# A change to a kernel

A Trainium2 kernel in raw Bass. Each change is traced through the code before it is run; then its result is given, and at the end why.

## The inputs

From the reference program:

~~~python
kernel_name = 'mk_seq_preln_d4_jaxref_r8_8ac91a'
~~~

The reference program's inputs, by name, type and shape:

~~~text
L0_attn_x: float32 [1, 2048, 128]
L0_attn_ln1_g: float32 [128]
L0_attn_ln1_b: float32 [128]
L0_attn_in_proj_w: float32 [128, 512]
L0_attn_conv_w: float32 [256, 1, 4]
L0_attn_conv_b: float32 [256]
L0_attn_x_proj_w: float32 [256, 40]
L0_attn_dt_proj_w: float32 [8, 256]
L0_attn_dt_proj_b: float32 [256]
L0_attn_A_log: float32 [256, 16]
L0_attn_D: float32 [256]
L0_attn_out_proj_w: float32 [256, 128]
L0_attn_ln2_g: float32 [128]
L0_attn_ln2_b: float32 [128]
L0_attn_ffn_w1: float32 [128, 512]
L0_attn_ffn_b1: float32 [512]
L0_attn_ffn_w2: float32 [512, 128]
L0_attn_ffn_b2: float32 [128]
L0_ffn_gate_w: float32 [128, 8]
L0_ffn_gate_b: float32 [8]
L0_ffn_w1: float32 [8, 128, 512]
L0_ffn_b1: float32 [8, 512]
L0_ffn_w2: float32 [8, 512, 128]
L0_ffn_b2: float32 [8, 128]
L1_attn_Wq: float32 [128, 128]
L1_attn_bq: float32 [128]
L1_attn_Wk: float32 [128, 128]
L1_attn_bk: float32 [128]
L1_attn_Wv: float32 [128, 128]
L1_attn_bv: float32 [128]
L1_attn_gamma: float32 [1]
L1_ffn_router_w: float32 [8, 128]
L1_ffn_w_gate: float32 [8, 128, 512]
L1_ffn_w_up: float32 [8, 128, 512]
L1_ffn_w_down: float32 [8, 512, 128]
L2_attn_Wq: float32 [128, 128]
L2_attn_bq: float32 [128]
L2_attn_Wk: float32 [128, 128]
L2_attn_bk: float32 [128]
L2_attn_Wv: float32 [128, 128]
L2_attn_bv: float32 [128]
L2_attn_Wo: float32 [128, 128]
L2_attn_bo: float32 [128]
L2_ffn_gate_w: float32 [128, 8]
L2_ffn_gate_b: float32 [8]
L2_ffn_w1: float32 [8, 128, 128]
L2_ffn_b1: float32 [8, 128]
L2_ffn_w2: float32 [8, 128, 128]
L2_ffn_b2: float32 [8, 128]
L2_ffn_w3: float32 [8, 128, 128]
L2_ffn_b3: float32 [8, 128]
L3_attn_w_qkv: float32 [128, 384]
L3_attn_w_o: float32 [128, 128]
L3_ffn_w1_w: float32 [512, 128]
L3_ffn_w1_s: float32 [512]
L3_ffn_w2_w: float32 [512, 128]
L3_ffn_w2_s: float32 [512]
L3_ffn_h1_w: float32 [512, 512]
L3_ffn_h1_s: float32 [512]
L3_ffn_h2_w: float32 [512, 512]
L3_ffn_h2_s: float32 [512]
L3_ffn_w3_w: float32 [128, 512]
L3_ffn_w3_s: float32 [128]
~~~

## The kernel

This version passes the check below. Parts that the changes do not touch are left out, as marked.

~~~python
from collections import namedtuple
from contextlib import ExitStack, contextmanager
import concourse.bass as bass
from concourse import mybir
F32 = mybir.dt.float32
BF16 = mybir.dt.bfloat16
U32 = mybir.dt.uint32
ALU = mybir.AluOpType
ACT = mybir.ActivationFunctionType
AX = mybir.AxisListType
ENGINE = mybir.EngineType
EVERY_ENGINE = [ENGINE.PE, ENGINE.Activation, ENGINE.Pool, ENGINE.DVE, ENGINE.SP]
# ... lines 13 to 19 left out
class Core:
    def __init__(self, nc, ctx, t):
        self.nc, self.ctx, self.t = nc, ctx, t
        self.N = t["x"].shape[0]
        self.T = self.N // P
        self.C = self.T // CT
        self.E = t["moe0_gate_w"].shape[1]
        self.L = 0
        self.bank = [ctx.enter_context(nc.psum_tensor(f"bank{i}", [P, 512], F32)) for i in range(8)]
        self.X = self.sb("X", [P, self.T, P])
# ... lines 30 to 32 left out
        self.stats = self.sb("stats", [P, self.T, 6])
# ... lines 34 to 48 left out
        self.ln_xn = self.sem("ln_xn")
        self.ln_tr = self.sem("ln_tr")
        self.ln_ev = self.sem("ln_ev")
        ROWS = (self.E * self.T + self.E) * P
# ... lines 53 to 60 left out
        self.slots = {n: nc.dram_tensor(f"{n}_slots", [ROWS, self.ROW], F32).ap() for n in ("moe0", "moe1")}
# ... lines 62 to 67 left out
    def fill(self, sp):
        sp.wait_ge(self.made_blank, 1)
        E, REGION = self.E, self.REGION
        for n in ("moe0", "moe1"):
            for e in range(E):
                rows = self.slots[n][e * REGION:(e + 1) * REGION].rearrange("(b p) r -> p b r", p=P)
                sp.dma_start(rows, self.blank[:, e, None, :].to_broadcast([P, REGION // P, self.ROW])).then_inc(self.filled, 16)
            rows = self.slots[n][E * REGION:].rearrange("(b p) r -> p b r", p=P)
            sp.dma_start(rows, self.blank[:, E:2 * E, :]).then_inc(self.filled, 16)
    def sb(self, name, shape, dt=F32, ctx=None):
        return (ctx or self.ctx).enter_context(self.nc.sbuf_tensor(name, shape, dt))
    def sem(self, name):
        handle = self.nc.alloc_semaphore(name=name)
        self.part_sems.append(handle)
        return handle
# ... lines 83 to 89 left out
class Norm:
    def __init__(self, k, sweeps, to=None):
        self.k, self.sweeps, self.L0, self.Q0 = k, sweeps, k.L, k.Q
# ... lines 93 to 98 left out
    def stats(self, dve, s):
        k, v, done, tiles = self.k, self.k.nc.vector, self.Q0 + s + 1, self.tiles(s)
        for i in tiles:
            last = v.bn_stats(k.stats[:, i, :], k.X[:, i, :])
        last.then_inc(k.ln_st, 1)
        k.wait_alone(dve, k.ln_st, done)
        for i in tiles:
            last = v.bn_aggr(k.meanvar[:, i, :], k.stats[:, i, :])
        last.then_inc(k.ln_mv, 1)
        dve.wait_ge(k.ln_mv, done)
        part = slice(tiles[0], tiles[-1] + 1)
        v.tensor_scalar(k.veps[:, part], k.meanvar[:, part, 1], EPS, None, ALU.add).then_inc(k.ln_ve, 1)
    def power(self, pool, s):
        k, tiles = self.k, self.tiles(s)
        part = slice(tiles[0], tiles[-1] + 1)
        pool.wait_ge(k.ln_ve, self.Q0 + s + 1)
        k.nc.gpsimd.tensor_tensor(k.rstd[:, part], k.veps[:, part], k.mhalf[:, part], ALU.pow).then_inc(k.ln_rs, 1)
    def rows(self, dve, c, keep=None):
        k, L = self.k, self.L0 + c
        dve.wait_ge(k.ln_rs, self.Q0 + self.sweep_of[c] + 1)
        if L >= 2 and keep is None:
            dve.wait_ge(k.ln_tr, L - 1)
        for i in range(CT):
            n = c * CT + i
            dst = k.xn[:, L % 2, i, :] if keep is None else keep[:, n, 0:P]
            last = k.nc.vector.tensor_scalar(dst, k.X[:, n, :], k.meanvar[:, n, 0:1],
                                             k.rstd[:, n:n + 1], ALU.subtract, ALU.mult)
        last.then_inc(k.ln_xn, 1)
    def turn(self, pe, c, bank, keep=None, behind=0):
        k, L = self.k, self.L0 + c
        pe.wait_ge(k.ln_xn, L + 1)
        if L > behind:
            pe.wait_ge(k.ln_ev, L - behind)
        for i in range(CT):
            src = k.xn[:, L % 2, i, :] if keep is None else keep[:, c * CT + i, 0:P]
            last = k.nc.tensor.transpose(bank[:, i * P:(i + 1) * P], src, k.ident[:])
        last.then_inc(k.ln_tr, 1)
    def take(self, act, c, bank):
        k = self.k
# ... lines 138 to 147 stand in the diff
        if (y, w) in self.TURNS:
            self.norm.turn(pe, self.TURNS[y, w], self.k.bank[6])
    def scalar_step(self, act, y, w):
        if (y, w) in self.TAKES:
            self.norm.take(act, self.TAKES[y, w], self.k.bank[6])
    def vector_step(self, dve, y, w):
        if (y, w) in self.STATS:
            dve.wait_ge(self.added, (self.STATS[y, w] + 1) * CT)
            self.norm.stats(dve, self.STATS[y, w])
        if (y, w) in self.ROWS:
            self.norm.rows(dve, self.ROWS[y, w])
    def pool_end(self, pool):
        for c in range(self.k.C - 1):
            self.norm.power(pool, c)
class Again:
    def __init__(self, k, X, to, sem):
        self.nc, self.C, self.L, self.Q, self.X, self.xnT = k.nc, k.C, 0, 0, X, to
        self.stats, self.meanvar, self.veps, self.rstd, self.mhalf = k.stats, k.meanvar, k.veps, k.rstd, k.mhalf
        self.xn, self.ident, self.passed, self.bank = k.xn, k.ident, k.passed, k.bank
        self.ln_st, self.ln_mv, self.ln_ve, self.ln_rs, self.ln_xn, self.ln_tr, self.ln_ev = (
            sem(n) for n in ("st", "mv", "ve", "rs", "xn", "tr", "ev"))
# ... lines 169 to 173 left out
    norm = Norm(a, tuple((c,) for c in range(chunks)))
# ... lines 175 to 194 left out
def mamba(k, r):
    nc, t, N, C, T = k.nc, k.t, k.N, k.C, k.T
# ... lines 197 to 199 left out
    R = t["dt_proj_w"].shape[0]
# ... lines 201 to 206 left out
    bank = k.bank
# ... lines 208 to 211 left out
    def wait(engine, sem, count):
        if count > 0:
            engine.wait_ge(sem, count)
    with tmp:
# ... lines 216 to 234 left out
        both = sb("both_norms", [P, T])
# ... lines 236 to 255 left out
        s_st, s_mv, s_ve, s_rs, s_xn, s_tr, s_tev, s_xo = (
            k.sem("m_" + n) for n in ("stats", "meanvar", "veps", "rstd", "xn", "turned", "xT", "xo"))
# ... lines 258 to 262 left out
        s_dtm, s_raw, s_abs, s_pos, s_exp, s_ln, s_A, s_dt, s_dtx, s_xb = (
# ... lines 264 to 327 left out
        def project_gpsimd(pool):
# ... lines 329 to 354 left out
            def add_bias(c):
                pool.wait_ge(s_xo, c + 1)
                xt = k.X[:, tiles_of(c), :]
# ... lines 358 to 376 left out
        def project_vector(dve):
            v = nc.vector
            def stats(c):
                dve.wait_ge(x_in[c], 16)
                for i in range(c * CT, (c + 1) * CT):
                    last = v.bn_stats(k.stats[:, i, :], k.X[:, i, :])
                last.then_inc(s_st, 1)
                dve.wait_ge(s_st, c + 1)
                for i in range(c * CT, (c + 1) * CT):
                    last = v.bn_aggr(k.meanvar[:, i, :], k.stats[:, i, :])
                last.then_inc(s_mv, 1)
# ... lines 388 to 457 left out
        def project_tensor(pe):
# ... lines 459 to 464 left out
            def turn(c):
                if c == 0:
                    pe.wait_ge(c_id, 1)
                pe.wait_ge(s_xn, c + 1)
                wait(pe, s_tev, c)
                for i in range(CT):
                    last = nc.tensor.transpose(bank[7][:, i * P:(i + 1) * P], k.xn[:, c % 2, i, :], k.ident[:])
                last.then_inc(s_tr, 1)
# ... lines 473 to 580 left out
        def scan_tensor(pe):
# ... lines 582 to 622 left out
            def turn(c):
                pe.wait_ge(f_xn, c + 1)
                if c == 0:
                    pe.wait_ge(q_dBx, U)
                wait(pe, f_tev, c)
                for i in range(CT):
                    last = nc.tensor.transpose(b_bank[:, i * P:(i + 1) * P], k.xn[:, c % 2, i, :], k.ident[:])
                last.then_inc(f_tr, 1)
# ... lines 631 to 741 left out
        def scan_vector(dve):
# ... lines 743 to 747 left out
            def residual(c):
                dve.wait_ge(o_mm, c + 1)
                xt = x1[:, tiles_of(c), :]
# ... lines 751 to 778 left out
            def stats(j):
                a, b = groups[j]
                dve.wait_ge(o_x1, b)
                for i in range(a * CT, b * CT):
                    last = v.bn_stats(k.stats[:, i, :], x1[:, i, :])
                last.then_inc(f_st, 1)
                dve.wait_ge(f_st, j + 1)
                for i in range(a * CT, b * CT):
                    last = v.bn_aggr(k.meanvar[:, i, :], k.stats[:, i, :])
                last.then_inc(f_mv, 1)
                dve.wait_ge(f_mv, j + 1)
                part = slice(a * CT, b * CT)
                v.tensor_scalar(k.veps[:, part], k.meanvar[:, part, 1], EPS, None, ALU.add).then_inc(f_ve, 1)
# ... lines 792 to 799 left out
            def add_x1(c):
                xt = k.X[:, tiles_of(c), :]
                v.tensor_tensor(xt, xt, x1[:, tiles_of(c), :], ALU.add).then_inc(f_x, 1)
            def add_ffn(c):
                dve.wait_ge(f_x, c + 1)
                dve.wait_ge(f_y, c + 1)
                xt = k.X[:, tiles_of(c), :]
# ... lines 807 to 834 left out
        def scan_gpsimd(pool):
# ... lines 836 to 849 left out
            def add_bias(c):
                pool.wait_ge(s_xo, c + 1)
                xt = k.X[:, tiles_of(c), :]
# ... lines 853 to 914 left out
        last = nc.vector.max(top[:, i, :], src[:, i, :])
# ... lines 916 to 918 left out
        last = nc.vector.max_index(ti[:, i, :], top[:, i, :], src[:, i, :])
# ... lines 920 to 922 left out
class Routing:
    def __init__(self, k, name, gated):
        t, C, T, E = k.t, k.C, k.T, k.E
# ... lines 926 to 930 left out
        sem = lambda n: k.sem(f"{name}_r_{n}")
# ... lines 932 to 938 left out
        self.here, self.before = sb("here", [P, C, E]), sb("before", [P, C + 1, E], BF16)
# ... lines 940 to 942 left out
        self.rows = [sb(f"rows{j}", [P, T, k.ROW]) for j in range(2)]
        self.g_w, self.g_mm, self.g_ex = sem("gate_w"), sem("gate_mm"), sem("gate_ex")
        self.s_st, self.s_mv, self.s_ve, self.s_rs, self.s_xn, self.s_tr, self.s_ev = (
            sem(n) for n in ("stats", "meanvar", "veps", "rstd", "rows", "turned", "xT"))
# ... lines 947 to 957 left out
    def of(self, c):
        return slice(c * CT, (c + 1) * CT)
# ... lines 960 to 971 left out
    def stats(self, dve, c):
        k, v, part = self.k, self.k.nc.vector, self.of(c)
        for i in range(c * CT, (c + 1) * CT):
            last = v.bn_stats(k.stats[:, i, :], k.X[:, i, :])
        last.then_inc(self.s_st, 1)
        dve.wait_ge(self.s_st, c + 1)
        for i in range(c * CT, (c + 1) * CT):
            last = v.bn_aggr(k.meanvar[:, i, :], k.stats[:, i, :])
        last.then_inc(self.s_mv, 1)
        dve.wait_ge(self.s_mv, c + 1)
        v.tensor_scalar(k.veps[:, part], k.meanvar[:, part, 1], EPS, None, ALU.add).then_inc(self.s_ve, 1)
    def power(self, pool, c):
        k, part = self.k, self.of(c)
        pool.wait_ge(self.s_ve, c + 1)
        k.nc.gpsimd.tensor_tensor(k.rstd[:, part], k.veps[:, part], k.mhalf[:, part], ALU.pow).then_inc(self.s_rs, 1)
# ... lines 987 to 993 left out
    def turn(self, pe, c):
        pe.wait_ge(self.s_xn, c + 1)
        if c == 2:
            pe.wait_ge(self.s_den, 2)
        elif c:
            pe.wait_ge(self.s_ev, (c + 1) // 2)
        for i in range(CT):
            last = self.k.nc.tensor.transpose(self.turn_bank(c)[:, i * P:(i + 1) * P], self.rows[0][:, c * CT + i, 0:P],
                                              self.k.ident[:])
        last.then_inc(self.s_tr, 1)
# ... lines 1004 to 1034 left out
    def exponentials(self, act, c):
        act.wait_ge(self.s_den, c + 1)
        self.k.nc.scalar.activation(self.ex[:, self.of(c)], self.den[:, self.of(c)], ACT.Exp).then_inc(self.g_ex, 1)
    def choose(self, dve, c):
        k, v, E, step, of = self.k, self.k.nc.vector, self.k.E, self.step, self.of
# ... lines 1040 to 1052 left out
        v.tensor_tensor(self.den[:, of(c)], self.top[:, of(c), 1], self.top[:, of(c), 0], ALU.subtract).then_inc(self.s_den, 1)
# ... lines 1054 to 1063 left out
    def slots_of(self, dve, c):
        k, v, E, step, of = self.k, self.k.nc.vector, self.k.E, self.step, self.of
# ... lines 1066 to 1068 left out
        v.reciprocal(share[0][:, of(c)], self.den[:, of(c)]).then_inc(self.s_share, 1)
# ... lines 1070 to 1078 left out
        v.tensor_copy(self.slot[:, :, of(c)], self.slotf[:, :, of(c)]).then_inc(self.s_slot, 1)
        dve.wait_ge(self.s_share, 2 * c + 1)
        v.tensor_tensor(share[1][:, of(c)], self.ex[:, of(c)], share[0][:, of(c)], ALU.mult).then_inc(self.s_share, 1)
# ... lines 1082 to 1094 left out
def experts(k, r, early, after, full, first):
    nc, t, C, T, E = k.nc, k.t, k.C, k.T, k.E
    bank, name, pre, gated = k.bank, r.name, r.name, r.gated
# ... lines 1098 to 1105 left out
    sem = lambda n: k.sem(f"{name}_{n}")
    def wait(engine, sem, count):
        if count > 0:
            engine.wait_ge(sem, count)
    with tmp:
# ... lines 1111 to 1118 left out
        over, tiles, ends = sb("over", [P, E, T]), sb("tiles", [P, E]), sb("ends", [P, E])
# ... lines 1120 to 1130 left out
        back = sb("back", [P, C, 2, CT, P])
# ... lines 1132 to 1140 left out
        of = lambda c: slice(c * CT, (c + 1) * CT)
        s_ld = [sem(f"load{b}") for b in range(NB)]
        s_out = [sem(f"out{b}") for b in range(NY)]
        s_tx, s_xT, s_wc, s_g, s_u, s_h1, s_hT, s_y, s_yw = (
# ... lines 1145 to 1151 stand in the diff
        def sent_out(engine, i):
            if i >= 0:
                engine.wait_ge(s_out[i % NY], 16 * (i // NY + 1))
        def values(engine, table, i, top_value):
            reason = "counted up to the number of tiles, and the expert is held below their number"
# ... lines 1157 to 1159 left out
        def fetch_answers(engine, j):
            rows_of_all = answers[j * k.N:(j + 1) * k.N, :].rearrange("(p t) d -> p t d", t=T)
            for c in range(C):
                engine.dma_start(back[:, c, j], rows_of_all[:, of(c), :]).then_inc(s_back[c], 16)
        with nc.Block() as block:
            @block.sync
            def _(sp):
# ... lines 1167 to 1181 left out
                for c in range(C):
                    sp.wait_ge(s_back[c], 16 * 2)
            @block.gpsimd
            def _(pool):
                if first:
                    r.scatter(pool, first - 1, CT // 2, CT)
                for c in range(first, C):
                    r.scatter(pool, c, 0, CT // 2)
                    if c + 2 < C:
                        r.power(pool, c + 2)
# ... lines 1192 to 1194 left out
                for i in range(NT):
                    if 2 <= i < NT - NB:
                        next(masks, None)
                    if i >= NT - NY:
                        next(columns, None)
                    pool.wait_ge(s_yw, i + 1)
# ... lines 1201 to 1211 stand in the diff
                    r.exponentials(act, c)
                    if c + 1 < C:
                        r.take_turned(act, c + 1)
# ... lines 1215 to 1302 left out
            def _(dve):
# ... lines 1304 to 1347 left out
                def inner(i):
# ... lines 1349 to 1355 left out
                    else:
                        bias = ba[:, bass.ds(experts_of[i], 1), :].rearrange("p o f -> p (o f)")
                        wait(dve, s_hT, i - 1)
                        v.tensor_tensor(tiles_of(h1[:, i % 2, :]), tiles_of(bank[1 + i % 2][:]),
                                        bias[:, :, None].to_broadcast([P, FB, P]), ALU.add).then_inc(s_h1, 1)
                def weigh(i):
# ... lines 1362 to 1367 left out
                    else:
                        wait(dve, s_yw, i - 1)
                        bias = bd[:, bass.ds(experts_of[i], 1), :].rearrange("p o d -> p (o d)")
                        v.tensor_tensor(yb[:, i % 2, :], bank[6 + i % 2][:, 0:P], bias, ALU.add).then_inc(s_yb, 1)
# ... lines 1372 to 1374 left out
                for i in range(-2, NT + 1):
# ... lines 1376 to 1380 left out
                        inner(i + 1)
                    if 0 <= i - 1:
# ... lines 1383 to 1403 stand in the diff
def linear(k, r, norm):
    nc, t, C, T = k.nc, k.t, k.C, k.T
    bank = k.bank
# ... lines 1407 to 1409 left out
    sem = lambda n: k.sem("lin_" + n)
    with tmp:
        wqk, bqk, wv = sb("wqk", [P, 2 * P]), sb("bqk", [1, 2 * P]), sb("wv", [P, P])
        bv, gam = sb("bv", [P, 1]), sb("gam", [P, 1])
        rows = sb("rows", [P, T, P + 4])
# ... lines 1415 to 1423 left out
        s_o, s_x, s_row = sem("o"), sem("x"), sem("row")
        s_bv, s_M, s_xb = sem("bv_spread"), sem("M"), sem("x_plus_bias")
        s_S, s_S1, s_T, s_TQ, s_r, s_rs = (sem(n) for n in ("gram", "gram_taken", "T", "T_taken", "r", "r_steps"))
        with nc.Block() as block:
# ... lines 1428 to 1455 left out
            def _(pe):
# ... lines 1457 to 1486 left out
                for c in range(C):
                    if c >= 2:
                        pe.wait_ge(s_x, c - 1)
# ... lines 1490 to 1567 left out
def deep(k, norm, window):
    nc, t, C, T, E = k.nc, k.t, k.C, k.T, k.E
    L0, bank = norm.L0, k.bank
# ... lines 1571 to 1575 left out
    sem = lambda n: k.sem("deep_" + n)
    units = E * C
    with tmp:
# ... lines 1579 to 1588 left out
        both = sb("both", [P, T, 64], BF16)
# ... lines 1590 to 1600 left out
        s_a, s_ae, s_b, s_be, s_y, s_ye, s_sp, s_pd, s_v, s_vs, s_vt, s_vte, s_o, s_x = (
# ... lines 1602 to 1604 left out
        def wait(engine, sem, count):
            if count > 0:
                engine.wait_ge(sem, count)
# ... lines 1608 to 1636 left out
        def tensor(pe):
            xT = lambda c: norm.to[:, c * CW:(c + 1) * CW]
            def turn(c):
                norm.turn(pe, c, bank[7])
# ... lines 1641 to 1771 left out
        def vector(dve, after_add):
# ... lines 1773 to 1842 left out
            for c in range(C):
                dve.wait_ge(s_o, c + 1)
                xt = k.X[:, c * CT:(c + 1) * CT, :]
# ... lines 1846 to 1848 left out
class Mixer:
    HEADS, HD = 16, P // 16
    G, R, RV, SLOTS, CONST, WINDOW = 8, 5, 7, 8, 6, 64
    SCALE = float(P // 16) ** -0.5
    def __init__(self, k, name, windowed):
        self.k, self.name, self.windowed, self.tmp, self.sems = k, name, windowed, ExitStack(), []
        HEADS, HD, SLOTS = self.HEADS, self.HD, self.SLOTS
# ... lines 1856 to 1874 left out
        self.norm2max = None if windowed else sb("norm2max", [P, 2 * HEADS])
        self.lw, self.s_zero, self.s_fixed, self.s_mask, self.s_scaled = (
            self.sem(n) for n in ("weights", "zeroed", "columns", "masks", "scaled"))
    def sem(self, name):
        handle = self.k.nc.alloc_semaphore(name=f"{self.name}_{name}")
        self.sems.append(handle)
        return handle
# ... lines 1882 to 1917 left out
        C = self.CONST
# ... lines 1919 to 1937 left out
        windowed, BW, HW, MW = self.windowed, self.BW, self.HW, self.MW
# ... lines 1939 to 1981 left out
    def ready(self, engine):
        engine.wait_ge(self.s_fixed, 1)
        engine.wait_ge(self.s_mask, self.MASKS[self.windowed])
        engine.wait_ge(self.s_scaled, 1)
@contextmanager
def softmax_mixer(k, m, norm, ahead=None):
    nc, t, C, T = k.nc, k.t, k.C, k.T
    bank, name, windowed = k.bank, m.name, m.windowed
    HEADS, HD, G, R, RV, SLOTS, CONST = m.HEADS, m.HD, m.G, m.R, m.RV, m.SLOTS, m.CONST
    BW, HW, MW = m.BW, m.HW, m.MW
    wqkv, bqkv, wo, bo, cs = m.wqkv, m.bqkv, m.wo, m.bo, m.cs
    q_mask, k_mask, qp, kp, mp, V, kT, norm2max = m.q_mask, m.k_mask, m.qp, m.kp, m.mp, m.V, m.kT, m.norm2max
# ... lines 1994 to 1996 left out
    sem = lambda n: k.sem(f"{name}_{n}")
    with tmp:
# ... lines 1999 to 2011 left out
        square = None if windowed else sb("square", [P, 2, HEADS, HD])
        norm2 = None if windowed else sb("norm2", [P, 2 * HEADS])
# ... lines 2014 to 2019 left out
        who = lambda y: min(y, OWN)
        qk_of = lambda y: (turned[who(y)][:] if windowed else
# ... lines 2022 to 2027 stand in the diff
        s_osb, s_t4, s_rec, s_on, s_t1, s_onT, s_pr, s_x, s_nm, s_x0 = (
            sem(n) for n in ("osb", "to_q", "rec", "on", "to_d", "onT", "proj", "x", "norm2", "X0"))
        def wait(engine, sem, count):
            if count > 0:
                engine.wait_ge(sem, count)
# ... lines 2033 to 2036 left out
        if ahead:
            ahead.added = s_x
        if not windowed:
            bound = float(((P + 1 - EXP_IS_ZERO) / 2.0) ** 2)
# ... lines 2041 to 2047 stand in the diff
        only_here = ExitStack()
        below = k.sb(name + "_below", [P, HEADS, HW], BF16, only_here)
        qkv_bank = lambda y: bank[2 + y] if y < EARLY else bank[6]
        def sync(sp):
            pass
        def qkv(pe, y):
            pe.wait_ge(k.ln_ev, norm.L0 + y // CT + 1)
            if y >= EARLY:
                wait(pe, s_raw, y)
# ... lines 2057 to 2059 left out
        def turn(pe, y, src, n, done):
            parted(pe, y, 4)
            for g in range(G):
                last = nc.tensor.transpose(bf16_bank(n)[:, g * P:(g + 1) * P],
                                           src[y % 2][:, 2 * g:2 * g + 2].rearrange("p h s d -> p (h s d)"),
                                           k.identb[:])
            last.then_inc(done, 1)
        def turn_q(pe, y):
            if y >= EARLY - 1:
                wait(pe, s_raw, min(y + 2, T))
# ... lines 2070 to 2084 left out
        def first_pass(pe, y, g):
# ... lines 2086 to 2088 left out
            wait(pe, s_mx, y * G + (g - 1))
            out = bank[g % 2]
            both = out[:, 0:2 * HW].rearrange("p (j q) -> p j q", j=2)
# ... lines 2092 to 2095 left out
        def second_pass(pe, y, g):
            if g == 0:
                if y == 0:
                    pe.wait_ge(s_raw, EARLY)
                pe.wait_ge(s_q2, y + 1)
            wait(pe, s_ex, y * G + (g - 1))
# ... lines 2102 to 2109 left out
        def values(pe, y, m):
# ... lines 2111 to 2113 left out
            pe.wait_ge(s_ex, y * G + 2 * m + 2)
# ... lines 2115 to 2122 left out
        def to_queries(pe, y):
            pe.wait_ge(s_osb, y + 1)
            wait(pe, s_x, y)
# ... lines 2126 to 2140 left out
        def tensor(pe, head=True):
            m.ready(pe)
            if head:
                norm.turn(pe, 0, bank[7])
            for y in range(EARLY):
                qkv(pe, y)
            turn_q(pe, 0)
            turn_k(pe, 0)
            turn_q(pe, 1)
            for y in range(FIRST, T + 2):
                if 1 <= y + 3 < C:
                    norm.turn(pe, y + 3, bank[7])
                for w in range(G):
                    if inside(y):
                        second_pass(pe, y, w)
                    if inside(y + 2):
                        first_pass(pe, y + 2, w)
                    if w == 0 and inside(y - 2):
                        project(pe, y - 2)
                    if w == 1 and inside(y + 3):
                        turn_k(pe, y + 3)
                    if w == 1 and inside(y - 1):
                        values(pe, y - 1, 3)
                    if w == 3 and inside(y + 5):
                        qkv(pe, y + 5)
                    if w in (3, 5, 7) and inside(y):
                        values(pe, y, (w - 3) // 2)
                    if w == 4 and inside(y - 1):
# ... lines 2169 to 2179 left out
        def take_raw(act, y):
# ... lines 2181 to 2184 left out
            nc.scalar.activation(raw[:, y % 2, :], qkv_bank(y)[:, 0:3 * P], ACT.Copy).then_inc(s_raw, 1)
        def high_parts(act, y):
            if windowed:
                rotated(act, y, 2)
            else:
                act.wait_ge(s_raw, y + 1)
# ... lines 2191 to 2196 left out
        def take_V(act, y):
            act.wait_ge(s_raw, y + 1)
            wait(act, s_pv, 4 * (y - RV + 2))
            nc.scalar.activation(V[:, y % RV, :, 0:HD], heads_of(raw[:, y % 2, 2 * P:3 * P]), ACT.Copy).then_inc(s_V, 1)
        def take_qT(act, y):
            act.wait_ge(s_tq, y + 1)
            wait(act, s_s, G * (y - 2))
            wait(act, s_q2, y - 2)
            nc.scalar.activation(qT[:, y % 3].rearrange("p g q -> p (g q)"), bf16_bank(6), ACT.Copy).then_inc(s_qT, 1)
        def take_kT(act, y, u):
            act.wait_ge(s_tk, y + 1)
            wait(act, s_t, G * (y - R + 2))
            rows = slice(64 * u, 64 * u + 64)
# ... lines 2210 to 2220 left out
        def scalar(act, head=True):
            m.ready(act)
            if head:
                norm.take(act, 0, bank[7])
# ... lines 2225 to 2234 left out
            take_kT(act, 0, 0)
            take_kT(act, 0, 1)
            high_parts(act, 2)
            take_V(act, 2)
            first_k = 2 if windowed else 3
            for y in range(FIRST, T + 1):
                if 1 <= y + 3 < C:
                    norm.take(act, y + 3, bank[7])
                for w in range(G):
                    if inside(y):
                        weights(act, y, w)
                    if w == 0 and inside(y + 3):
                        take_qT(act, y + 3)
                    if w == 2 and inside(y - 1) and not windowed:
                        copy_values(act, y - 1)
                    if w in (first_k, first_k + 1) and inside(y + 3):
                        take_kT(act, y + 3, w - first_k)
                    if w == 4 and windowed and inside(y + 5):
                        take_raw(act, y + 5)
                    if w == 5 and inside(y + 5):
                        take_V(act, y + 5)
                    if w == (7 if windowed else 6) and inside(y + 5):
# ... lines 2257 to 2259 left out
        def add_bias(dve, y):
            dve.wait_ge(s_qkv, y + 1)
            wait(dve, s_hi, y - 1)
# ... lines 2263 to 2268 stand in the diff
            if g == 0:
                wait(dve, s_mp, 5 * (y - 1))
            for j in range(2):
                last = nc.vector.tensor_tensor_reduce(out=below[:, 2 * g + j, :], in0=bank[g % 2][:, j * HW:(j + 1) * HW], in1=q_mask[:],
# ... lines 2273 to 2289 stand in the diff
            if n == 0:
                dve.wait_ge(s_mx, y * G + G)
                wait(dve, s_mt, y)
                last = v.tensor_copy(at(0), mx[:, y % 2])
            else:
# ... lines 2295 to 2297 left out
                elif n == 2:
                    last = v.tensor_copy(at(1), mleft[:, 0])
                elif n == 3:
# ... lines 2301 to 2304 left out
        def maxima_onto_q(dve, y):
            dve.wait_ge(s_mt, y + 1)
            wait(dve, s_t, G * (y - 1))
# ... lines 2308 to 2325 left out
        def add(dve, y):
# ... lines 2327 to 2329 left out
            nc.vector.tensor_tensor(k.X[:, y, :], bank[7][:, P:2 * P], k.X[:, y, :], ALU.add).then_inc(s_x, 1)
        def rotate(engine, e, y):
            engine.wait_ge(s_raw, y + 1)
# ... lines 2333 to 2345 left out
        def split(engine, e, y):
            engine.wait_ge(s_hi, y + 1)
            done, n = (s_sp_v, y) if y < OWN else (s_sp_p, y - OWN)
            split_in_parts(k, engine, n, qk_of(y), qp[y % 2], kp[y % 2], left[who(y)], done, first=False, e=e)
        def vector_head(dve, c, added=None):
            if c == 1:
                wait(dve, added, 1 if added else 0)
                norm.stats(dve, 0)
            if c == C - 1:
                norm.rows(dve, 0)
                wait(dve, added, C if added else 0)
                norm.stats(dve, 1)
# ... lines 2358 to 2364 stand in the diff
                if n == 1:
                    last = v.tensor_reduce(both_max[:, 0:2], bank[6][0:1, 0:2 * P].rearrange("p (a q) -> p a q", a=2), AX.X,
                                           ALU.max)
                elif n == 2:
                    last = v.tensor_tensor(both_max[:, 2:3], both_max[:, 0:1], both_max[:, 1:2], ALU.mult)
                elif n == 3:
                    last = v.tensor_scalar(both_max[:, 3:4], both_max[:, 2:3], bound, None, ALU.is_le)
                else:
                    last = v.tensor_copy(flag[:], both_max[:, 3:4])
            last.then_inc(s_f, 1)
        def vector(dve):
            v = nc.vector
            m.ready(dve)
            for y in range(OWN):
                if windowed:
                    rotate(dve, v, y)
                else:
# ... lines 2382 to 2398 stand in the diff
                bias = not windowed and inside(y + 5)
                for w in range(G):
                    if inside(y + 2):
                        maximum(dve, y + 2, w)
                    if w == 0 and inside(y + 1):
                        split_maxima(dve, y + 1, 0)
                    if w < 4 and inside(y + 1):
                        split_maxima(dve, y + 1, w + 1)
                    if w == 1 and inside(y - 2):
                        add(dve, y - 2)
                    if w == 2 and inside(y - 1) and windowed:
                        take_values(dve, y - 1)
                    if w == 4 and bias:
                        add_bias(dve, y + 5)
                    if w == 5 and inside(y - 1):
# ... lines 2414 to 2424 stand in the diff
                    if ahead:
                        ahead.vector_step(dve, y, w)
        def gpsimd(pool, head=True):
            if head:
# ... lines 2429 to 2443 stand in the diff
        only_here.close()
        if not windowed:
# ... lines 2446 to 2460 left out
def split_in_parts(k, pool, y, qk, qp, kp, left, s_sp, first=True, e=None):
    g = e or k.nc.gpsimd
    HEADS, HD = qk.shape[2], qk.shape[3]
# ... lines 2464 to 2481 left out
def all_keys(k, name, b, tmp):
    nc, T, bank = k.nc, k.T, k.bank
    HEADS, HD = 16, P // 16
    G, ROWS = HEADS // 2, 6 * HD + 4
    unit = lambda n: [2 * (4 * (n // 2) + m) + n % 2 for m in range(4)]
    sb = lambda n, shape, dt=F32: k.sb(f"{name}_all_{n}", shape, dt, tmp)
    sem = lambda n: k.sem(f"{name}_all_{n}")
    kT, qT = sb("kT", [P, T, G * P], BF16), sb("qT", [P, T, G * P], BF16)
    V = sb("V", [P, T, HEADS, HD])
# ... lines 2491 to 2499 left out
    (s_bi, s_xs, s_qkv, s_raw, s_sp, s_kt, s_qt, s_ev, s_ks, s_s, s_tm, s_mx, s_mp, s_mt, s_q2, s_kv, s_t, s_ex, s_pv,
     s_osb, s_t4, s_rec, s_on, s_t1, s_onT, s_pr, s_x) = (
        sem(n) for n in ("bias", "xs", "qkv", "raw", "split", "kt", "qt", "ev", "ks", "s", "tile_max", "mx", "mp", "mt",
                         "q2", "kv", "t", "ex", "pv", "osb", "to_q", "rec", "on", "to_d", "onT", "proj", "x"))
    with nc.Block() as block:
# ... lines 2505 to 2519 left out
        def _(act):
# ... lines 2521 to 2523 left out
            with act.Fori(0, T) as y:
# ... lines 2525 to 2528 left out
                copy(V[:, one].rearrange("p o h d -> p (o h d)"), part(2)).then_inc(s_raw, 1)
# ... lines 2530 to 2534 left out
        def _(pool):
# ... lines 2536 to 2551 left out
            with pool.Fori(0, T) as y:
                k.wait_alone(pool, s_raw, y + 1)
                split_in_parts(k, pool, y, qk, b["qp"], b["kp"], b["left"], s_sp)
    with nc.Block() as block:
        def scores(near, far, y, z, n, operands, done):
            nc.tensor.matmul(bank[n][:], k.identb[:], near[:], start=True, stop=False, skip_group_check=True)
            for m, h in enumerate(unit(n)):
                dst = bank[n][:, m * P:(m + 1) * P]
                rows = slice(64 * (h % 2), 64 * (h % 2) + ROWS)
# ... lines 2561 to 2664 left out
class LastFeedForward(NormAhead):
    def __init__(self, k, norm, out):
        self.k, self.norm, self.out = k, norm, out
# ... lines 2668 to 2672 left out
        sem = lambda n: k.sem("f3_" + n)
# ... lines 2674 to 2685 left out
        self.s_ab, self.s_sg, self.s_a, self.s_m, self.s_g, self.s_y, self.s_ys, self.s_x = (
            sem(n) for n in ("ab", "sg", "a", "m", "g", "y", "ys", "x"))
# ... lines 2688 to 2693 left out
    def sync(self, sp):
# ... lines 2695 to 2706 left out
        rows = self.out.rearrange("(t p) d -> p t d", p=P)
        pairs = k.T // 2
        for n in range(pairs):
            pair = slice(2 * n, 2 * n + 2)
            sp.wait_ge(self.s_x, n + 1)
            sp.dma_start(rows[:, pair], k.X[:, pair]).then_inc(k.stored, 16)
# ... lines 2713 to 2715 left out
    def pair(self, pe, n):
        k, bank = self.k, self.k.bank
        q, f = divmod(n, self.FB)
        if f == 0:
            pe.wait_ge(k.ln_ev, self.norm.L0 + q + 1)
# ... lines 2721 to 2727 left out
    def tensor(self, pe):
        k, FB, bank, C = self.k, self.FB, self.k.bank, self.k.C
        for it in range(C // 2):
# ... lines 2731 to 2739 left out
            for layer in range(2):
                for b in range(2):
# ... lines 2742 to 2748 left out
                    if it == 0 and layer == 0 and b == 0:
                        pe.wait_ge(k.ln_ev, self.norm.L0 + C)
# ... lines 2751 to 2770 left out
        k, FB, bank, C = self.k, self.FB, self.k.bank, self.k.C
# ... lines 2772 to 2791 left out
    def vector(self, dve):
        k, FB, bank, C = self.k, self.FB, self.k.bank, self.k.C
        v = k.nc.vector
        for it in range(C // 2):
# ... lines 2796 to 2812 left out
            for b in range(2):
                for h in range(CT // 2):
                    n = (it * 2 + b) * (CT // 2) + h
                    dve.wait_ge(self.s_y, n + 1)
                    if n >= CT // 2:
                        dve.wait_ge(self.s_x, n - CT // 2 + 1)
# ... lines 2819 to 2822 left out
                    v.tensor_tensor(k.X[:, pair], k.X[:, pair], two, ALU.add).then_inc(self.s_x, 1)
def program(nc, t, out):
    with ExitStack() as ctx:
        k = Core(nc, ctx, t)
        lin_norm = Norm(k, ((0,), (1,), (2,), (3,)))
        decay_norm = Norm(k, ((0,), (1, 2, 3)))
        deep_norm = Norm(k, ((0,), (1,), (2,), (3,)), k.blank[:].rearrange("p a r -> p (a r)")[:, 0:k.N])
        window_norm = Norm(k, ((0,), (1, 2, 3)))
        last_norm = Norm(k, ((0,), (1,), (2,), (3,)))
        routing = Routing(k, "moe0", gated=False)
        mamba(k, routing)
        k.end_part()
        k.part_sems += routing.sems
# ... lines 2836 to 2838 left out
        with decay.tmp:
# ... lines 2840 to 2843 left out
            experts(k, routing, decay, decay_norm, True, first=0)
# ... lines 2845 to 2866 left out
        last = LastFeedForward(k, last_norm, out)
# ... lines 2868 to 2953 left out
~~~

## The check

Each version is built for the chip and then run in the instruction-level simulator with its race detector on. The run must end, and the outputs must be finite and agree with the reference within bounds. A version can fail by a data race, a semaphore race, a deadlock, NaN or inf, wrong values, a read of memory that it has not written, or a refusal by the build. The simulator fills memory that was never written with NaN and refuses most reads of bytes that still belong to an earlier tile.

## Change 1, to the kernel above

~~~diff
--- before.py
+++ after.py
@@ -138,10 +138,10 @@
         act.wait_ge(k.ln_tr, self.L0 + c + 1)
         k.nc.scalar.activation(self.to[:, c * CW:(c + 1) * CW], bank[:], ACT.Copy).then_inc(k.ln_ev, 1)
 class NormAhead:
-    TURNS = {(15, 2): 0, (15, 5): 1, (16, 0): 2}
-    STATS = {(14, 0): 0, (14, 3): 1, (14, 6): 2}
-    ROWS = {(15, 0): 0, (15, 3): 1, (15, 6): 2}
-    TAKES = {(15, 3): 0, (15, 6): 1, (16, 0): 2}
+    STATS = {(11, 2): 0, (12, 2): 1, (14, 2): 2}
+    ROWS = {(13, 2): 0, (15, 2): 1, (15, 3): 2}
+    TURNS = {(14, 2): 0, (15, 4): 1, (16, 0): 2}
+    TAKES = {(14, 4): 0, (15, 6): 1, (16, 0): 2}
     def __init__(self, k, norm):
         self.k, self.norm = k, norm
     def tensor_step(self, pe, y, w):
@@ -1145,7 +1145,7 @@
             sem(n) for n in ("tx", "xT", "w_copied", "g", "u", "h1", "hT", "y", "yw"))
         s_yb = sem("y_plus_b")
         y_read = s_yw if gated else s_yb
-        s_back, s_sum, s_sum_odd, s_x = [sem(f"back{c}") for c in range(C)], sem("sum"), sem("sum_odd"), sem("x")
+        s_back, s_sum, s_x = [sem(f"back{c}") for c in range(C)], sem("sum"), sem("x")
         hidden_done = s_u if gated else s_g
         def loaded(engine, i):
             engine.wait_ge(s_ld[i % NB], 16 * (i // NB + 1))
@@ -1201,11 +1201,7 @@
                     index = xg[:, i % NB, P:P + 1].bitcast(U32)
                     nc.gpsimd.indirect_dma_start(answers, bass.IndirectOffsetOnAxis(index, 0), yw[:, i % NY, :], None)\
                         .then_inc(s_out[i % NY], 16)
-                pool.wait_ge(s_back[1], 16 * 2)
-                nc.gpsimd.tensor_tensor(back[:, 1, 0], back[:, 1, 0], back[:, 1, 1], ALU.add).then_inc(s_sum_odd, 1)
                 after.power(pool, 0)
-                pool.wait_ge(s_back[3], 16 * 2)
-                nc.gpsimd.tensor_tensor(back[:, 3, 0], back[:, 3, 0], back[:, 3, 1], ALU.add).then_inc(s_sum_odd, 1)
             @block.scalar
             def _(act):
                 for c in range(first, C):
@@ -1383,21 +1379,23 @@
                         weigh(i - 1)
                     if i >= 0:
                         next(zeros, None)
-                def onto_x(c):
-                    xt = k.X[:, of(c), :]
-                    dve.wait_ge(*((s_sum, c // 2 + 1) if c % 2 == 0 else (s_sum_odd, c // 2 + 1)))
-                    v.tensor_tensor(xt, xt, back[:, c, 0], ALU.add).then_inc(s_x, 1)
                 def both(c):
                     dve.wait_ge(s_back[c], 16 * 2)
                     v.tensor_tensor(back[:, c, 0], back[:, c, 0], back[:, c, 1], ALU.add).then_inc(s_sum, 1)
+                def onto_x(c):
+                    xt = k.X[:, of(c), :]
+                    dve.wait_ge(s_sum, c + 1)
+                    v.tensor_tensor(xt, xt, back[:, c, 0], ALU.add).then_inc(s_x, 1)
                 both(0)
                 onto_x(0)
                 dve.wait_ge(s_x, 1)
                 after.stats(dve, 0)
-                both(2)
+                both(1)
                 onto_x(1)
                 if full:
                     after.rows(dve, 0)
+                both(2)
+                both(3)
                 onto_x(2)
                 onto_x(3)
     r.tmp.close()
@@ -2022,6 +2020,7 @@
                            raw[:, y % 2, 0:2 * P].rearrange("p (a h d) -> p a h d", a=2, d=HD))
         s_qkv, s_raw, s_hi, s_V, s_tq, s_tk, s_qT, s_kT = (
             sem(n) for n in ("qkv", "raw", "high", "V", "turn_q", "turn_k", "qT", "kT"))
+        s_longest = sem("longest")
         s_rot_v, s_rot_p, s_sp_v, s_sp_p = (sem(n) for n in ("rot_vector", "rot_pool", "split_vector", "split_pool"))
         s_s, s_mx, s_mp, s_mt, s_q2, s_t, s_ex, s_pv = (
             sem(n) for n in ("s", "mx", "mp", "mt", "q2", "t", "ex", "pv"))
@@ -2041,7 +2040,7 @@
             flag = sb("flag", [1, 1], U32)
             small, both_max = sb("small", [P, 2]), sb("both", [1, 4])
             s_f = sem("flag")
-        FLAG_AT = T - 4
+        FLAG_AT = T - 3
         inside = lambda y: 0 <= y < T
         FIRST = -2
         EARLY = FIRST + 5
@@ -2263,6 +2262,7 @@
             wait(dve, s_V, y - 1)
             if y >= 2:
                 parted(dve, y - 2, 1)
+                dve.wait_ge(s_nm, 4 * (y - 2) + 1)
             nc.vector.tensor_tensor(raw[:, y % 2, :], qkv_bank(y)[:, 0:3 * P], bqkv[:], ALU.add).then_inc(s_raw, 1)
         def maximum(dve, y, g):
             dve.wait_ge(s_s, y * G + (g + 1))
@@ -2273,17 +2273,22 @@
                                                       scale=-1.0, scalar=NOTHING, op0=ALU.add, op1=ALU.min,
                                                       accum_out=mx[:, y % 2, 2 * g + j:2 * g + j + 1])
             last.then_inc(s_mx, 1)
-        def lengths(dve, y, n):
-            v = nc.vector
-            wait(dve, s_nm, 3 * y + n)
-            if n == 0:
-                dve.wait_ge(s_raw, y + 1)
-                last = v.tensor_tensor(square[:], qk_of(y), qk_of(y), ALU.mult)
-            elif n == 1:
-                last = v.tensor_reduce(norm2[:], square[:].rearrange("p a h d -> p (a h) d"), AX.X, ALU.add)
-            else:
-                last = v.tensor_tensor(norm2max[:], norm2[:], norm2max[:], ALU.max)
-            last.then_inc(s_nm, 1)
+        def lengths(pool, y):
+            g = nc.gpsimd
+            pool.wait_ge(s_raw, y + 1)
+            wait(pool, s_longest, y)
+            g.tensor_tensor(square[:], qk_of(y), qk_of(y), ALU.mult).then_inc(s_nm, 1)
+            pool.wait_ge(s_nm, 4 * y + 1)
+            g.tensor_tensor(square[:, :, :, 0:4], square[:, :, :, 0:4], square[:, :, :, 4:8], ALU.add).then_inc(s_nm, 1)
+            pool.wait_ge(s_nm, 4 * y + 2)
+            g.tensor_tensor(square[:, :, :, 0:2], square[:, :, :, 0:2], square[:, :, :, 2:4], ALU.add).then_inc(s_nm, 1)
+            pool.wait_ge(s_nm, 4 * y + 3)
+            ends = square[:].rearrange("p a h d -> p (a h) d")
+            g.tensor_tensor(norm2[:], ends[:, :, 0], ends[:, :, 1], ALU.add).then_inc(s_nm, 1)
+        def longest(dve, y):
+            dve.wait_ge(s_nm, 4 * y + 4)
+            nc.vector.tensor_tensor(norm2max[:], norm2[:], norm2max[:], ALU.max).then_inc(s_longest, 1)
+            dve.wait_ge(s_longest, y + 1)
         def split_maxima(dve, y, n):
             v = nc.vector
             at = lambda n: mp[:, :, CONST, n]
@@ -2358,7 +2363,7 @@
         def band_is_enough(dve, n):
             v = nc.vector
             if n == 0:
-                dve.wait_ge(s_nm, 3 * T)
+                dve.wait_ge(s_longest, T)
                 last = v.tensor_reduce(small[:], norm2max[:].rearrange("p (a h) -> p a h", a=2), AX.X, ALU.max)
             else:
                 dve.wait_ge(s_f, n + 1)
@@ -2382,17 +2387,13 @@
                     add_bias(dve, y)
             for y in range(OWN):
                 split(dve, v, y)
-                if not windowed:
-                    for n in range(3):
-                        lengths(dve, y, n)
                 if not windowed and y == 0:
                     add_bias(dve, 2)
             if not windowed:
                 norm.stats(dve, 1)
+            if not windowed:
+                longest(dve, 0)
             norm.rows(dve, 1)
-            if not windowed:
-                for n in range(3):
-                    lengths(dve, 2, n)
             for y in range(FIRST, T + 2):
                 if 1 <= y + 4 < C:
                     norm.rows(dve, y + 4)
@@ -2414,11 +2415,11 @@
                         normalise(dve, y - 1)
                     if w == 6 and inside(y + 1):
                         maxima_onto_q(dve, y + 1)
+                    if w == 6 and not windowed and inside(y + 3):
+                        longest(dve, y + 3)
                     if w == 7 and inside(y - 1):
                         take_features(dve, y - 1)
-                    if w >= 5 and bias:
-                        lengths(dve, y + 5, w - 5)
-                    if not windowed and (y, w) == (FLAG_AT - 1, 3):
+                    if not windowed and (y, w) == (FLAG_AT - 1, 7):
                         band_is_enough(dve, 0)
                     if not windowed and y == FLAG_AT and w >= 4:
                         band_is_enough(dve, w - 3)
@@ -2429,15 +2430,21 @@
                 norm.power(pool, 0)
             norm.power(pool, 1)
             m.ready(pool)
+            if not windowed:
+                lengths(pool, 0)
             for y in range(OWN, T):
                 if windowed:
                     rotate(pool, nc.gpsimd, y)
                 split(pool, nc.gpsimd, y)
+                if not windowed:
+                    lengths(pool, y - 1)
                 if y == 4 and not windowed:
                     nc.gpsimd.tensor_copy(X0[:], k.X[:]).then_inc(s_x0, 1)
                     pool.wait_ge(s_x0, 1)
                     nc.gpsimd.tensor_tensor(k.X[:], k.X[:], bo[:, None, :].to_broadcast([P, T, P]), ALU.add)\
                         .then_inc(s_x0, 1)
+            if not windowed:
+                lengths(pool, T - 1)
             if ahead:
                 ahead.pool_end(pool)
         yield Engines(sync, gpsimd, tensor, scalar, vector), vector_head
~~~

### Trace

1. The diff, hunk by hunk.
 - `NormAhead`: new (y, w) positions for STATS, ROWS, TURNS and TAKES. Touches `k.stats`, `k.meanvar`, `k.xn`, `bank[6]` and the `ln_*` semaphores.
 - `experts` declarations: `s_sum_odd` goes.
 - `experts` Pool tail: the adds of `back` chunks 1 and 3 and their waits go; `after.power(pool, 0)` stays.
 - `experts` Vector tail: `both(1)` and `both(3)` now on Vector; `onto_x(c)` waits `s_sum >= c + 1`.
 - New semaphore `s_longest`; `FLAG_AT` goes from T-4 to T-3.
 - `add_bias`: new wait `s_nm >= 4 * (y - 2) + 1` for y >= 2.
 - `lengths` moves from Vector to Pool in four ops over `square` and `norm2`; `longest` on Vector updates `norm2max`.
 - `band_is_enough(0)` waits `s_longest >= T`.
 - `vector`: the old `lengths` calls go; `longest(0)` follows `norm.stats(dve, 1)`; `longest(y + 3)` at w == 6; the flag starts at (FLAG_AT - 1, 7).
 - `gpsimd`: `lengths(0)` after `m.ready`, `lengths(y - 1)` after each `split(y)`, `lengths(T - 1)` at the end.

2. The `experts` tail. Vector runs both(0), onto_x(0), stats(0), both(1), onto_x(1), rows(0), both(2), both(3), onto_x(2), onto_x(3). `s_sum` is raised once per `both`: to 1 before onto_x(0) needs 1, to 2 before onto_x(1) needs 2, to 4 before onto_x(2) and onto_x(3) need 3 and 4. Each `both(c)` still waits `dve.wait_ge(s_back[c], 16 * 2)`, so both answers have landed. Pool now waits only on `ln_ve` inside `after.power(pool, 0)`, raised by `after.stats(dve, 0)`, which Vector reaches without Pool after the answers arrive. `after.rows` needs `ln_rs` from that power. No cycle here.

3. `NormAhead` positions. With T = 16 and CT = 4 (`FLAG_AT` and the tables imply it), STATS (11, 2) needs `added >= 4`; `add(dve, y - 2)` at (11, 1) has already issued tile 9. (12, 2) needs 8 and tile 10 is issued. (14, 2) needs 12 and tile 12 was issued at (14, 1). Are the old normaliser's values still wanted? Its last rows are at `y + 4 = 3`, y = -1, long before. ROWS 2 at (15, 3) needs `ln_tr >= L - 1`, the turn of chunk 0 at PE (14, 2); that turn needs rows 0 from (13, 2). These counts do not wait on themselves.

4. `bank[6]` under the moved turn. Turn 0 at PE (14, 2) writes `bank[6]`, while `band_is_enough(1)` reads it on Vector at (13, 4). PE at (14, 0) waits `s_q2 >= 15` in `second_pass`. The tail of `maxima_onto_q`, which would presumably raise that count at Vector (13, 6), is left out. This order is plausible but not shown in full.

5. The new `lengths` operands. `tensor_tensor` on Pool reads `raw` and `square` and writes `square` and `norm2`. `square` and `norm2` come from `sb`, and `raw` is fed to Pool's `split` already, so no PSUM operand appears. HD = 8, so columns 0:4 + 4:8, then 0:2 + 2:4, then 0 + 1 sum all eight squares. Each step waits for the previous count 4y+1, 4y+2, 4y+3. For the next tile, `wait(pool, s_longest, y)` holds until Vector has read `norm2`. The Vector side waits 4y + 4. The arithmetic and the buffer handover agree.

6. The reuse of `raw`. `add_bias(y)` overwrites slot `y % 2`, which `lengths(y - 2)` reads in its first op. The new wait `4 * (y - 2) + 1` covers that read. For y = 2 it is `s_nm >= 1`. The data hazard is closed, but the wait now makes Vector depend on Pool at that place. Where does Vector meet it, and can Pool get there?

7. Vector's start in the version that is not windowed. In order: `m.ready`, `add_bias(0)`, `add_bias(1)`, then the second loop: `split(dve, v, 0)` followed at y == 0 by `add_bias(dve, 2)`. (The old calls give `lengths` for range(OWN), then 2, then 3 onward, so OWN = 2.) Only after that loop comes
 `if not windowed: norm.stats(dve, 1)`.
 So Vector stands at `dve.wait_ge(s_nm, 1)` before any op of `norm.stats(dve, 1)`.

8. Pool's start in the same version. The lines are `norm.power(pool, 1)`, `m.ready(pool)`, then the new `lengths(pool, 0)`. `power(1)` opens with `pool.wait_ge(k.ln_ve, self.Q0 + s + 1)`, that is Q0 + 2. The `power(1)` call is outside `if head`, so it always runs. The first increment of `s_nm` is the `.then_inc(s_nm, 1)` in `lengths(pool, 0)`, after that wait in Pool's stream. The Trainium skill gives each engine one program counter and instruction stream, and a wait on the Pool sequencer holds what stands behind it.

9. Can `ln_ve` reach Q0 + 2 another way? The normaliser here is `decay_norm`, with sweeps `((0,), (1, 2, 3))`. `experts` calls `after.stats(dve, 0)`, giving Q0 + 1. The second increment is the `v.tensor_scalar(k.veps...)...then_inc(k.ln_ve, 1)` in `stats(dve, 1)`. `vector_head` also holds a `norm.stats(dve, 1)`, but `vector` makes its own call exactly when not windowed, so using both would run sweep 1 twice; the `experts` tail also already supplies stats(0) and, when `full`, rows(0), the work of that head. `Again` has its own semaphores, and `ahead` runs its stats only inside the later y loop of the same Vector stream. No other printed source can raise it first.

10. Can `s_nm` reach 1 another way? The Vector `lengths` that raised it is removed. The only remaining `then_inc(s_nm, 1)` lines are the four in `lengths(pool, y)`. In the code before the change, `add_bias(2)` waited for no Pool length, so `stats(1)` could be reached and `power(1)` released.

11. The cycle: Vector in `add_bias(2)` waits for `s_nm >= 1`; that needs Pool's `lengths(0)`; Pool waits in `power(1)` for `ln_ve >= Q0 + 2`; that needs Vector's `stats(1)`, which stands behind `add_bias(2)`. Neither wait depends on timing. Left-out lines of `parted` could only add waits, not raise these two semaphores from elsewhere by anything printed.

12. Remaining places. `longest(15)` at y = 12, w = 6 gives `s_longest = 16` before `band_is_enough(0)` at (12, 7), so that count is right. The PSUM order of step 4 comes later than the cycle. The certain fault is the Vector-Pool cycle at the start of the decay mixer, after `experts` completes. The forecast is a run that stops there.

Verdict before the run: it deadlocks (chance of passing: 4 in 100).

### Result

The version deadlocked.

~~~text
DeadlockException: Deadlock detected!
simulate(): machine quiescent with 25 timeline(s) still parked — deadlock:
  core 0 I-11486: parked on SemWait { wait: SyncWait { sync_type: semaphore, id: 104, ant_name: Some("ln_ve"), wait_mode: sem_ge_imm, wait_value: Some(6), wait_reg: None }, receive_overhead_ns: 35 }
  core 0 I-11883: parked on SemWait { wait: SyncWait { sync_type: semaphore, id: 127, ant_name: Some("decay_split_vector"), wait_mode: sem_ge_imm, wait_value: Some(8), wait_reg: None }, receive_overhead_ns: 29 }
  core 0 I-14431: parked on SemWait { wait: SyncWait { sync_type: semaphore, id: 117, ant_name: Some("decay_raw"), wait_mode: sem_ge_imm, wait_value: Some(3), wait_reg: None }, receive_overhead_ns: 4 }
[cut]
~~~

## Trying a fix

Step 11 found this cycle. The parked wait on ln_ve for 6 is Pool's power(1), because lin_norm's four sweeps make Q0 4. The wait on decay_raw for 3 needs add_bias(2), which stands at its s_nm wait. Pool must supply lengths(0) before power(1); the wait in add_bias still guards raw.

~~~diff
--- before.py
+++ after.py
@@ -2429,8 +2429,8 @@
             if head:
                 norm.power(pool, 0)
+            if not windowed:
+                lengths(pool, 0)
             norm.power(pool, 1)
             m.ready(pool)
-            if not windowed:
-                lengths(pool, 0)
             for y in range(OWN, T):
                 if windowed:
~~~

lengths(0) needs only s_raw >= 1 from add_bias(0), which precedes the cycle and follows Vector's m.ready. It raises s_nm to 4, so add_bias(2) and then stats(1) run and release power(1). Later tiles hold: add_bias(y + 5) needs lengths(y + 3), whose s_longest comes from the iteration before. The remaining risks are the moved flag and normaliser around bank[6], partly in left-out lines, and a semaphore race that the deadlock hid. Chance of passing: 77 in 100.

The patched version passed the check.

The run confirms that calling `lengths(pool, 0)` before `power(1)` removes the deadlock, and that no later fault fails this check; the patched version was not run on a chip. The patch cures the fault and keeps the whole change. It gives up that `power(1)` and `m.ready(pool)` stood ahead of `lengths(0)` in Pool's stream. Moving `norm.stats(dve, 1)` ahead of `add_bias(dve, 2)` on Vector is another place.

## Why change 1 failed

A wait can be met only if no increment that it must count stands, in its own engine's stream, behind a wait that needs, directly or through other engines, something that the waiting engine does only later. Before the change `add_bias(2)` waited for no Pool length, so Vector reached `stats(1)` unaided. The order of the waits comes from the code. The Trainium skill, on debugging hangs, names unsatisfiable semaphore waits as a cause, so a chip would hang too.

The trace in hindsight. Steps 7, 8 and 11 decided it, and they hold. Step 7's OWN = 2 was inferred; `decay_split_vector` >= 8 fits two tiles of four increments. Step 9's argument about `vector_head` rested on call sites left out; the park at `ln_ve` >= 6 shows that no other source had raised it. Step 4's `bank[6]` order rested on the left-out tail of `maxima_onto_q`; the patched version keeps the moved turn and flag positions and passed with the race detector on, which bears that order out for the simulator.

To carry over. When work moves to another engine and a buffer reuse gains a cross-engine wait, walk both startup streams in order and check that no increment that the wait must count stands behind a wait that needs, directly or through other engines, something that the waiting engine does only later.
